# A change to a kernel

A Trainium2 kernel in raw Bass. Each change is traced through the code before it is run; then its result is given, and at the end why.

## The inputs

From the reference program:

~~~python
kernel_name = 'mk_vit_tower_cls_d2_tok_img1024_r4_6027a5'
~~~

The reference program's inputs, by name, type and shape:

~~~text
x: float32 [16, 64, 256, 4]
cls_tok: float32 [1, 1, 256]
L0_tok_Wq_w: float32 [64, 64]
L0_tok_Wq_b: float32 [64]
L0_tok_Wk_w: float32 [64, 64]
L0_tok_Wk_b: float32 [64]
L0_tok_Wv_w: float32 [64, 64]
L0_tok_Wv_b: float32 [64]
L0_tok_w_bias: float32 [256, 256]
L0_tok_out_w: float32 [256, 256]
L0_tok_out_b: float32 [256]
L0_tok_ln_g: float32 [256]
L0_tok_ln_b: float32 [256]
L0_tok_local_mask: bool [256, 256]
L0_attn_W_k: float32 [256, 256]
L0_attn_W_v: float32 [256, 256]
L0_attn_W_q: float32 [256, 256]
L0_ffn_gate_w: float32 [8, 256]
L0_ffn_gate_b: float32 [8]
L0_ffn_w1: float32 [8, 256, 1024]
L0_ffn_b1: float32 [8, 1024]
L0_ffn_w3: float32 [8, 256, 1024]
L0_ffn_b3: float32 [8, 1024]
L0_ffn_w2: float32 [8, 512, 256]
L0_ffn_b2: float32 [8, 256]
L0_ffn_sw1: float32 [256, 1024]
L0_ffn_sb1: float32 [1024]
L0_ffn_sw3: float32 [256, 1024]
L0_ffn_sb3: float32 [1024]
L0_ffn_sw2: float32 [512, 256]
L0_ffn_sb2: float32 [256]
L1_attn_W_Q: float32 [256, 256]
L1_attn_W_K: float32 [256, 256]
L1_attn_W_V: float32 [256, 256]
L1_attn_W_O: float32 [256, 256]
L1_ffn_w_gate: float32 [1024, 256]
L1_ffn_w_up: float32 [1024, 256]
L1_ffn_w_down: float32 [256, 1024]
~~~

## The kernel

This version passes the check below. Parts that the changes do not touch are left out, as marked.

~~~python
from contextlib import ExitStack
import concourse.bass as bass
from concourse import mybir
P = 128
D = 256
NB = 16
L = 256
C = 64
HT = 4
NT = 2 * NB + 2
CLS = 2 * NB
EPS = 1e-5
E = 8
# ... lines 14 to 21 stand in the diff
F32 = mybir.dt.float32
BF16 = mybir.dt.bfloat16
I32 = mybir.dt.int32
U8 = mybir.dt.uint8
U32 = mybir.dt.uint32
# ... lines 27 to 32 stand in the diff
    def round(self, n):
        assert self.k in (0, self.per), (self.k, self.per)
        self.base, self.k = n * self.per, 0
    def then_wait(self, instruction, passed=None):
        instruction.then_inc(self.sem, 1)
        self.k += 1
        value = self.base + self.k
        if passed:
            if not isinstance(value, int):
                value = self.engine.to_reg(value)
            self.engine.wait_ge(*passed)
        self.engine.wait_ge(self.sem, value)
class Memory:
    def __init__(self, nc, stack, prefix):
        self.nc, self.stack, self.prefix = nc, stack, prefix
    def sb(self, name, shape, dt=F32):
        return self.stack.enter_context(self.nc.sbuf_tensor(self.prefix + name, shape, dt))
    def ps(self, name, shape, dt=F32):
        return self.stack.enter_context(self.nc.psum_tensor(self.prefix + name, shape, dt))
    def sem(self, name):
        return self.nc.alloc_semaphore(self.prefix + name)
def over(ap, axis, count):
    a = ap.unsqueeze(axis)
    shape = list(a.shape)
    shape[axis] = count
    return a.broadcast_to(shape)
def tokenizer(nc, H, args):
    with ExitStack() as stack:
# ... lines 61 to 69 left out
        ident = m.sb("ident", [P, P])
# ... lines 71 to 91 left out
        zeroed = m.sem("zeroed")
# ... lines 93 to 113 left out
        block = stack.enter_context(nc.Block())
        @block.sync
        def _(sp):
# ... lines 117 to 123 left out
            sp.wait_ge(zeroed, 1)
            sp.dma_start(H[0:NB, CLS, :], args["cls_row"].partition_broadcast(NB)).then_inc(class_in, 16)
            def load(i, b, first):
                n = 2 * i + b
                if not first:
                    sp.wait_ge(qkv_done, n - 1)
                    sp.wait_ge(normed, n - 1)
                sp.dma_start(xa[b][:, :, :], args["tok_x"][bass.ds(n, 1)].rearrange(
                    "o c (h l) -> (o c) h l", h=HT)).then_inc(xa_in[b], 16)
                sp.dma_start(xr[b][:, :, :], args["tok_xr"][bass.ds(n, 1)].rearrange(
                    "o (s p) d -> (o p) s d", p=P)).then_inc(xr_in[b], 16)
# ... lines 135 to 141 left out
        def _(pool):
# ... lines 143 to 150 left out
            steps = Steps(pool, m.sem("pool_ln"), 2)
# ... lines 152 to 167 left out
        def _(pe):
# ... lines 169 to 180 left out
            def mixed(i, b):
                n = 2 * i + b
                pe.wait_ge(mix_done, n + 1)
                pe.wait_ge(exps_done, n + 1)
                for t in range(2):
                    for s in range(2):
                        last = nc.tensor.matmul(ps_nd[:, t, :, :], ew[:, s, t * P:(t + 1) * P],
                                                mix[:, s, :, :], start=s == 0, stop=s == 1)
                last.then_inc(nd_done, 1)
# ... lines 190 to 218 left out
        def _(act):
# ... lines 220 to 232 left out
            def copy(i, b):
                n = 2 * i + b
                act.wait_ge(yT_done, n + 1)
                nc.scalar.activation(yT[:, :, :], ps_yT[:, :, :], ACT.Copy).then_inc(yT_copied, 1)
# ... lines 237 to 246 left out
        def _(dve):
# ... lines 248 to 261 left out
            def gate(i, b):
# ... lines 263 to 298 left out
def recurrence(nc, H, xs, args):
    NBLK, BW = 32, 8
    U = 2 * NBLK + 1
    GROUPS = [(0, 33), (33, U)]
    with ExitStack() as stack:
        m = Memory(nc, stack, "rec_")
        w = m.sb("w", [P, 2, 3 * D])
        ident = m.sb("ident", [P, P])
        mhalf = m.sb("mhalf", [P, 2])
        eps = m.sb("eps", [P, 2])
        half = m.sb("half", [P, U])
# ... lines 310 to 312 left out
        xn = m.sb("xn", [P, 2, D])
        xT = m.sb("xT", [P, 2, 2 * P])
# ... lines 315 to 320 left out
        row = m.sb("row", [1, 3 * D])
        S = m.sb("S", [P, U, BW, BW])
# ... lines 323 to 334 left out
        ps_xT = m.ps("ps_xT", [P, 2, 2 * P])
# ... lines 336 to 348 left out
        xT_done = m.sem("xT_done")
        xT_copied = m.sem("xT_copied")
# ... lines 351 to 361 left out
        block = stack.enter_context(nc.Block())
        @block.sync
        def _(sp):
# ... lines 365 to 373 left out
            xs_v = xs[0:ROUTED * MT, :].rearrange("(p g r) d -> g p (r d)", p=P, r=8)
# ... lines 375 to 386 left out
        def _(pool):
# ... lines 388 to 409 left out
            def gate(i, b):
# ... lines 411 to 416 left out
                tiles = H[:, bass.ds(2 * n, 2), :]
# ... lines 418 to 436 left out
        def _(pe):
# ... lines 438 to 459 left out
        def _(act):
# ... lines 461 to 474 left out
            def gate(i, b):
# ... lines 476 to 505 left out
        def _(dve):
            stat_steps = Steps(dve, m.sem("dve_stat"), 1)
            ksq_steps = Steps(dve, m.sem("dve_ksq"), 1)
            kn_steps = Steps(dve, m.sem("dve_kn"), 3)
            pre_steps = [Steps(dve, m.sem(f"dve_pre{g}"), 4) for g in range(2)]
            post_steps = [Steps(dve, m.sem(f"dve_post{g}"), 1) for g in range(2)]
            def normalise(k, tiles):
# ... lines 513 to 515 left out
                stat_steps.then_wait(last, (state_zero, 1))
# ... lines 517 to 519 left out
                dve.wait_ge(xT_done, k)
# ... lines 521 to 525 left out
            def sums(n, b):
# ... lines 527 to 529 left out
                ksq_steps.then_wait(nc.vector.tensor_tensor(ksq[:, :, :], k, k, ALU.mult))
                nc.vector.tensor_reduce(ss[:, :], ksq[:, :, :], axis=AX.X, op=ALU.add).then_inc(ss_done, 1)
            def unit(n, b):
                kn_steps.round(n)
                dve.wait_ge(nrm_done, n + 1)
                kn_steps.then_wait(nc.vector.tensor_scalar(nrm[:, :], nrm[:, :], 1e-6, None, ALU.add))
                kn_steps.then_wait(nc.vector.reciprocal(rn[:, :], nrm[:, :]))
                kn_steps.then_wait(nc.vector.tensor_tensor(kn[b][:, :, :], kvq[b][:, 0], over(rn[:, :], 2, BW),
                                                           ALU.mult))
            def pre(n, b, g):
                lo, hi = GROUPS[g]
                steps = pre_steps[g]
# ... lines 542 to 544 left out
                steps.then_wait(nc.vector.tensor_tensor(t, s, over(k, 2, BW), ALU.mult))
                steps.then_wait(nc.vector.tensor_reduce(got[:, lo:hi], t, axis=AX.X, op=ALU.add))
                steps.then_wait(nc.vector.tensor_tensor(delta[:, lo:hi], kvq[b][:, 1, lo:hi], got[:, lo:hi],
                                                        ALU.subtract))
                steps.then_wait(nc.vector.tensor_tensor(t, over(delta[:, lo:hi], 3, BW), over(k, 2, BW), ALU.mult))
                nc.vector.tensor_tensor(s, s, t, ALU.add).then_inc(pre_done[g], 1)
            def post(i, b, g):
# ... lines 552 to 556 left out
                post_steps[g].then_wait(nc.vector.tensor_tensor(t, S[:, lo:hi], over(kvq[b][:, 2, lo:hi], 2, BW),
# ... lines 558 to 582 left out
            normalise(NB, lambda s: H[:, 2 * n + 2 + s, :])
# ... lines 584 to 586 left out
            post(NB // 2 - 1, 0, 1)
            unit(n + 1, 1)
            n = NB - 1
            pre(n, 1, 0)
# ... lines 591 to 597 stand in the diff
        mhalf = m.sb("mhalf", [P, 2])
        eps = m.sb("eps", [P, 2])
        ones = m.sb("ones", [P, P])
        earlier = m.sb("earlier", [P, P])
        gw = m.sb("gw", [P, 2, E])
        gb = m.sb("gb", [P, E])
# ... lines 604 to 610 stand in the diff
        mv = m.sb("mv", [P, 2, 2])
        rstd = m.sb("rstd", [P, 2])
        logits = m.sb("logits", [P, NT, E])
        top = m.sb("top", [P, NT])
        scores = m.sb("scores", [P, NT, E])
        biased = m.sb("biased", [P, NT, E])
        tied = m.sb("tied", [P, NT, E])
        chosen = [m.sb(f"chosen{k}", [P, NT, E]) for k in range(2)]
        taken = m.sb("taken", [P, NT, E])
        upto = m.sb("upto", [P, E, NT])
        one_row = m.sb("one_row", [P, NT])
        tiles_of = m.sb("tiles_of", [P, E])
        ends = m.sb("ends", [P, E])
        start = m.sb("start", [P, E])
        row = m.sb("row", [P, NT, E])
        tmp = m.sb("tmp", [P, NT, E])
        ended = m.sb("ended", [P, ROUTED, E])
        owner = m.sb("owner", [P, ROUTED])
        placef = m.sb("placef", [P, NT])
        ps_xT = m.ps("ps_xT", [P, 2, 2 * P])
        ps_lg = m.ps("ps_lg", [P, 2, E])
        ps_rank = m.ps("ps_rank", [P, NT, E])
        ps_total = m.ps("ps_total", [P, NT, E])
# ... lines 634 to 639 left out
        xT_done = m.sem("xT_done")
        xT_copied = m.sem("xT_copied")
        lg_done = m.sem("lg_done")
        lg_copied = m.sem("lg_copied")
        less_max = m.sem("less_max")
# ... lines 645 to 653 stand in the diff
        def _(sp):
            sp.dma_start(gw[:, :, :], args["gate_wT"].rearrange("(c p) e -> p c e", p=P)).then_inc(consts_in, 16)
            sp.dma_start(gb[:, :], args["gate_b"].partition_broadcast(P)).then_inc(consts_in, 16)
            sp.dma_start(earlier[:, :], args["earlier"]).then_inc(consts_in, 16)
# ... lines 658 to 667 stand in the diff
            nc.gpsimd.memset(eps[:, :], EPS).then_inc(consts, 1)
            nc.gpsimd.memset(ones[:, :], 1.0).then_inc(consts, 1)
            nc.gpsimd.memset(one_row[:, :], 1.0).then_inc(consts, 1)
            nc.gpsimd.memset(ident[:, :], 0.0).then_inc(consts, 1)
            pool.wait_ge(consts, 5)
            nc.gpsimd.affine_select(out=ident[:, :], in_=ident[:, :], compare_op=ALU.not_equal, fill=1.0,
                                    base=0, pattern=[[-1, P]], channel_multiplier=1).then_inc(ident_done, 1)
            steps = Steps(pool, m.sem("pool_rstd"), 1)
            with pool.Fori(0, PAIRS) as k:
                steps.round(k)
# ... lines 678 to 692 stand in the diff
            pe.wait_ge(consts_in, 6 * 16)
            with pe.Fori(0, PAIRS) as k:
                pe.wait_ge(xn_done, k + 1)
                for c in range(2):
                    for s in range(2):
                        last = nc.tensor.transpose(ps_xT[:, c, s * P:(s + 1) * P],
                                                   xp[:, s, c * P:(c + 1) * P], ident[:, :])
                last.then_inc(xT_done, 1)
                pe.wait_ge(xT_copied, k + 1)
# ... lines 702 to 712 left out
        def _(act):
            with act.Fori(0, PAIRS) as k:
                act.wait_ge(xn_done, k + 1)
                nc.scalar.activation(xn[:, bass.ds(2 * k, 2), :], xp[:, :, :], ACT.Copy)
                act.wait_ge(xT_done, k + 1)
                nc.scalar.activation(xT[:, :, :], ps_xT[:, :, :], ACT.Copy).then_inc(xT_copied, 1)
            act.wait_ge(less_max, 1)
            nc.scalar.activation(scores[:, :, :], scores[:, :, :], ACT.Exp).then_inc(exp_done, 1)
        @block.vector
        def _(dve):
            stat_steps = Steps(dve, m.sem("dve_stat"), 1)
            dve.sem_inc(lg_copied, 1)
            dve.wait_ge(consts_in, 6 * 16)
            with dve.Fori(0, PAIRS) as k:
# ... lines 727 to 729 left out
                stat_steps.then_wait(last, (consts_in, 6 * 16))
# ... lines 731 to 739 left out
                nc.vector.tensor_copy(logits[:, bass.ds(2 * k, 2), :], ps_lg[:, :, :]).then_inc(lg_copied, 1)
            one = Steps(dve, m.sem("dve_route"), 100)
            dve.wait_ge(lg_copied, PAIRS + 1)
            go = one.then_wait
# ... lines 744 to 774 left out
            go(v.tensor_tensor_scan(ends[:, :], one_row[:, 0:E], tiles_of[:, :], 0.0, ALU.mult, ALU.add))
            go(v.tensor_tensor(start[:, :], ends[:, :], tiles_of[:, :], ALU.subtract))
            go(v.tensor_scalar(start[:, :], start[:, :], float(MT), None, ALU.mult))
            go(v.tensor_tensor(row[:, :, :], upto[:, :, :].rearrange("p e t -> p t e"), ps_total[:, :, :],
                               ALU.subtract))
            go(v.tensor_tensor(row[:, :, :], row[:, :, :], ps_rank[:, :, :], ALU.add))
            go(v.tensor_tensor(row[:, :, :], row[:, :, :], over(start[:, :], 1, NT), ALU.add))
            for k in range(2):
                go(v.tensor_tensor(tmp[:, :, :], row[:, :, :], chosen[k][:, :, :], ALU.mult))
                go(v.tensor_reduce(placef[:, :], tmp[:, :, :], axis=AX.X, op=ALU.add))
                go(v.tensor_copy(place[k][:, :, 0], placef[:, :]))
# ... lines 786 to 805 stand in the diff
        gl = m.sb("gl", [P, 2, MT])
        glc = m.sb("glc", [P, 2, MT])
        th = m.sb("th", [P, MT])
# ... lines 809 to 820 stand in the diff
        x3_done = m.sem("x3_done")
        half_gate = m.sem("half_gate")
        th_done = m.sem("th_done")
        h_done = m.sem("h_done")
# ... lines 825 to 855 stand in the diff
            nc.gpsimd.memset(ident[:, :], 0.0).then_inc(zeroed, 1)
# ... lines 857 to 967 stand in the diff
                    .then_inc(half_gate, 1)
# ... lines 969 to 1034 stand in the diff
        m = Memory(nc, stack, "pj_")
        w = m.sb("w", [P, 2, 3 * D])
        cos = m.sb("cos", [P, 2, DH])
        sin = m.sb("sin", [P, 2, DH])
        ident = m.sb("ident", [P, P])
# ... lines 1040 to 1045 left out
        xT = m.sb("xT", [P, 2, 2 * P])
# ... lines 1047 to 1049 left out
        ps_xT = m.ps("ps_xT", [P, 2, 2 * P])
# ... lines 1051 to 1054 left out
        zeroed = m.sem("zeroed")
# ... lines 1056 to 1059 left out
        xT_done = m.sem("xT_done")
        xT_copied = m.sem("xT_copied")
# ... lines 1062 to 1064 left out
        added = m.sem("added")
# ... lines 1066 to 1069 left out
        PAIRS = NT // 2
        block = stack.enter_context(nc.Block())
        @block.sync
        def _(sp):
            sp.dma_start(w[:, :, :], args["att_w"].rearrange("(c p) n -> p c n", p=P)).then_inc(consts_in, 16)
            sp.dma_start(cos[:, :, :], args["rope_cos"].rearrange("(s p) j -> p s j", p=P)).then_inc(consts_in, 16)
            sp.dma_start(sin[:, :, :], args["rope_sin"].rearrange("(s p) j -> p s j", p=P)).then_inc(consts_in, 16)
            sp.wait_ge(v_copied, PAIRS + 1)
            sp.dma_start(vcls, qkv[0:NB, CLS, 2 * D:3 * D]).then_inc(vcls_out, 16)
            sp.wait_ge(vcls_out, 16)
        @block.gpsimd
        def _(pool):
            pool.sem_inc(added, 1)
            nc.gpsimd.memset(mhalf[:, :], -0.5).then_inc(consts, 1)
            nc.gpsimd.memset(eps[:, :], EPS).then_inc(consts, 1)
            nc.gpsimd.memset(ident[:, :], 0.0).then_inc(consts, 1)
# ... lines 1086 to 1088 left out
            nc.gpsimd.memset(kpad[:, :, :], 0.0).then_inc(zeroed, 1)
            nc.gpsimd.memset(class_keys[:, :, :, :], 0.0).then_inc(zeroed, 1)
            steps = Steps(pool, m.sem("pool_rstd"), 1)
            def root(k):
                steps.round(k)
                pool.wait_ge(var_done, k + 1)
                steps.then_wait(nc.gpsimd.tensor_tensor(rstd[:, :], mv[:, :, 1], eps[:, :], ALU.add))
                nc.gpsimd.tensor_tensor(rstd[:, :], rstd[:, :], mhalf[:, :], ALU.pow).then_inc(rstd_done, 1)
            root(0)
            with pool.Fori(0, PAIRS - 1) as k:
                root(k + 1)
                pool.wait_ge(turned, k + 2)
                nc.gpsimd.tensor_tensor(qkv[:, bass.ds(2 * k, 2), 0:2 * D], straight[:, :, :], crossed[:, :, :],
                                        ALU.add).then_inc(added, 1)
        @block.tensor
        def _(pe):
            pe.wait_ge(ident_done, 1)
            pe.wait_ge(consts_in, 3 * 16)
            with pe.Fori(0, PAIRS) as k:
# ... lines 1108 to 1112 left out
                last.then_inc(xT_done, 1)
                pe.wait_ge(xT_copied, k + 1)
# ... lines 1115 to 1127 left out
        def _(act):
# ... lines 1129 to 1148 left out
        def _(dve):
# ... lines 1150 to 1182 left out
def attention(nc, qkv, class_keys, vcls, args):
    G = AH // 4
    R = AH // 2
    QK = 0.25
    with ExitStack() as stack:
        m = Memory(nc, stack, "at_")
        ident = m.sb("ident", [P, P])
# ... lines 1190 to 1208 left out
        zeroed = m.sem("zeroed")
# ... lines 1210 to 1229 left out
        block = stack.enter_context(nc.Block())
        @block.sync
        def _(sp):
            sp.dma_start(vc[:, :], vcls[0:1, :].broadcast_to([P, D])).then_inc(vc_in, 16)
            with sp.Fori(1, NB) as n:
                sp.wait_ge(o_read, n + 1)
                sp.dma_start(vc[:, :], vcls[bass.ds(n, 1), :].broadcast_to([P, D])).then_inc(vc_in, 16)
        @block.gpsimd
        def _(pool):
# ... lines 1239 to 1254 left out
        def _(pe):
# ... lines 1256 to 1272 left out
            def turn(n, r):
                pe.wait_ge(exp_done, R * n + r + 2)
                pe.wait_ge(pT_copied, R * n + r + 1)
                for hh in range(2):
                    for c in range(3):
                        last = nc.tensor.transpose(ps_t[:, hh, c * P:(c + 1) * P],
                                                   pr[r % 2][:, hh, c * P:(c + 1) * P], ident[:, :])
                last.then_inc(pT_done, 1)
# ... lines 1281 to 1317 left out
        def _(act):
# ... lines 1319 to 1328 left out
            def sequence(n):
# ... lines 1330 to 1332 left out
                for r in range(R):
# ... lines 1334 to 1336 left out
                    for hh in range(2):
                        h = 2 * r + hh
                        nc.scalar.activation(pr[r % 2][:, hh, 0:P], ps_s[r % 2][:, hh, 0:P], ACT.Exp,
                                             bias=nmx[:, h, 0:1], scale=QK)
                        last = nc.scalar.activation(pr[r % 2][:, hh, P:3 * P], ps_s[r % 2][:, hh, P:3 * P], ACT.Exp,
                                                    bias=nmx[:, h, 1:2], scale=QK)
# ... lines 1343 to 1351 left out
        def _(dve):
# ... lines 1353 to 1356 left out
            def maxima(n, r):
# ... lines 1358 to 1361 left out
                mx_steps.then_wait(nc.vector.tensor_reduce(mx[:, two, 1], ps_s[r % 2][:, :, P:3 * P],
                                                           axis=AX.X, op=ALU.max))
# ... lines 1364 to 1405 left out
def bitlinear_ffn(nc, H, att, args, out):
    F = 1024
    FC = F // P
    with ExitStack() as stack:
        m = Memory(nc, stack, "ff_")
        ident = m.sb("ident", [P, P])
# ... lines 1412 to 1430 left out
        xn = m.sb("xn", [P, D])
# ... lines 1432 to 1437 left out
        half_gate = [m.sb(f"half_gate{b}", [P, 1]) for b in range(2)]
# ... lines 1439 to 1456 left out
        w_in = m.sem("w_in")
# ... lines 1458 to 1465 left out
        h_done = m.sem("h_done")
# ... lines 1467 to 1478 left out
        down_done = m.sem("down_done")
        res_done = m.sem("res_done")
        stored = [m.sem(f"stored{b}") for b in range(2)]
        block = stack.enter_context(nc.Block())
        @block.sync
        def _(sp):
            sp.dma_start(wf[:, :, :], args["ffn_gu"].rearrange("(c p) n -> p c n", p=P)).then_inc(w_in, 16)
            sp.dma_start(wdf[:, :, :], args["ffn_down"].rearrange("(c p) n -> p c n", p=P)).then_inc(w_in, 16)
            sp.dma_start(wo[:, :, :], args["att_wo"].rearrange("(c p) n -> p c n", p=P)).then_inc(w_in, 16)
            for b in range(2):
                sp.sem_inc(stored[b], 16)
            with sp.Fori(0, NB) as i:
                for b in range(2):
                    sp.wait_ge(res_done, 2 * i + b + 1)
                    sp.dma_start(out[bass.ds(i, 1), 1 + b * P:1 + (b + 1) * P, :].rearrange("o p d -> (o p) d"),
                                 res[b][:, :]).then_inc(stored[b], 16)
            sp.wait_ge(res_done, 2 * NB + 1)
            sp.dma_start(out[:, 0, :], res[0][0:NB, :]).then_inc(stored[0], 16)
            sp.wait_ge(stored[0], 16 * (NB + 2))
            sp.wait_ge(stored[1], 16 * (NB + 1))
        @block.gpsimd
        def _(pool):
# ... lines 1501 to 1509 left out
            steps = Steps(pool, m.sem("pool_rstd"), 1)
# ... lines 1511 to 1516 left out
        def _(pe):
# ... lines 1518 to 1536 left out
            def up(t):
                pe.wait_ge(xqT_copied, t + 1)
                pe.wait_ge(gu_read, t + 1)
                for j in range(4):
                    for c in range(2):
                        last = nc.tensor.matmul(ps_gu[:, j // 2, (j % 2) * 512:(j % 2) * 512 + 512], xqT[:, c, :],
                                                wq[:, c, j * 512:(j + 1) * 512], start=c == 0, stop=c == 1)
                last.then_inc(gu_done, 1)
            def down(t):
                pe.wait_ge(zq_done, t + 1)
                for c in range(FC):
                    last = nc.tensor.transpose(ps_zqT[:, c, :], zq[:, c * P:(c + 1) * P], ident16[:, :])
                last.then_inc(zqT_done, 1)
                pe.wait_ge(zqT_copied, t + 1)
                for c in range(FC):
                    last = nc.tensor.matmul(ps_d[:, :], zqT[:, c, :], wdq[:, c, :], start=c == 0, stop=c == FC - 1)
                last.then_inc(down_done, 1)
# ... lines 1554 to 1563 left out
        def _(act):
            def take(t, b):
                act.wait_ge(aoT_done, t)
                nc.scalar.activation(ao[b][:, :], att[:, bass.ds(t, 1), 0:D], ACT.Copy).then_inc(ao_copied, 1)
# ... lines 1568 to 1577 left out
            def down(t):
                act.wait_ge(zr_done, t + 1)
                nc.scalar.activation(zq[:, :], zr[:, :], ACT.Copy, bias=-MAGIC).then_inc(zq_done, 1)
            def copy_z(t):
                act.wait_ge(zqT_done, t + 1)
                nc.scalar.activation(zqT[:, :, :], ps_zqT[:, :, :], ACT.Copy).then_inc(zqT_copied, 1)
# ... lines 1584 to 1599 left out
        def _(dve):
            v = nc.vector
            setup = Steps(dve, m.sem("dve_setup"), 100)
            go = setup.then_wait
            dve.wait_ge(w_in, 3 * 16)
# ... lines 1605 to 1624 left out
            front_steps = Steps(dve, m.sem("dve_front"), 9)
            up_steps = Steps(dve, m.sem("dve_up"), 7)
            dve.sem_inc(gu_read, 1)
            def front(t, b):
                front_steps.round(t)
                go = front_steps.then_wait
                dve.wait_ge(h_done, t + 1)
# ... lines 1632 to 1644 left out
            def up(t, b):
                up_steps.round(t)
                go = up_steps.then_wait
# ... lines 1648 to 1659 left out
            def final(i, b):
                t = 2 * i + b
                dve.wait_ge(down_done, t + 1)
                dve.wait_ge(stored[b], 16 * i + 16)
# ... lines 1664 to 1666 left out
            with dve.Fori(0, NB) as i:
                for b in range(2):
                    t = 2 * i + b
                    up(t, b)
                    front(t + 1, 1 - b)
# ... lines 1672 to 1682 stand in the diff
            recurrence(nc, H, xs, args)
# ... lines 1684 to 1693 stand in the diff
            queries_keys_values(nc, H, qkv, class_keys, vcls, args)
            attention(nc, qkv, class_keys, vcls, args)
            bitlinear_ffn(nc, H, qkv, args, out)
def expert_rows(np, a):
    def up(w, sw):
        w = np.concatenate([w, sw[None]])
        return w.reshape(E + 1, 2, P, I, 2).transpose(0, 2, 1, 4, 3)
    def bias(b, sb):
        b = np.concatenate([b, sb[None]])
        return b.reshape(E + 1, I // P, P, 2).transpose(0, 2, 1, 3)
    w13 = np.stack([up(a["L0_ffn_w1"], a["L0_ffn_sw1"]), up(a["L0_ffn_w3"], a["L0_ffn_sw3"])], axis=3)
    w2 = np.concatenate([a["L0_ffn_w2"], a["L0_ffn_sw2"][None]]).reshape(E + 1, I // P, P, D).transpose(0, 2, 1, 3)
    b13 = np.stack([bias(a["L0_ffn_b1"], a["L0_ffn_sb1"]), bias(a["L0_ffn_b3"], a["L0_ffn_sb3"])], axis=3)
# ... lines 1707 to 1743 left out
    arrays, args = {}, {}
    for name, v in laid.items():
        arrays[name + "_dram"] = np.ascontiguousarray(v)
        args[name] = nc.dram_tensor(name + "_dram", v.shape, mybir.dt.from_np(v.dtype), kind="ExternalInput").ap()
# ... lines 1748 to 1751 left out
~~~

## The check

Each version is built for the chip and then run in the instruction-level simulator with its race detector on. The run must end, and the outputs must be finite and agree with the reference within bounds. A version can fail by a data race, a semaphore race, a deadlock, NaN or inf, wrong values, a read of memory that it has not written, or a refusal by the build. The simulator fills memory that was never written with NaN and refuses most reads of bytes that still belong to an earlier tile.

## Change 1, to the kernel above

~~~diff
--- before.py
+++ after.py
@@ -14,8 +14,7 @@
 I = 512
 MT = 256
 ROUTED = 2 * NB * (L + 1) // MT + E
-SHARED = NT * P // MT
-MTILES = ROUTED + SHARED
+EXPERT_COLS = 2 * 2 * 2 * I + I // P * D + I // P * 4
 AH = 16
 DH = D // AH
 MAGIC = 1.5 * 2 ** 23
@@ -27,6 +26,7 @@
 ALU = mybir.AluOpType
 ACT = mybir.ActivationFunctionType
 AX = mybir.AxisListType
+LAST = "E"
 class Steps:
     def __init__(self, engine, sem, per):
         self.engine, self.sem, self.per, self.base, self.k = engine, sem, per, 0, 0
@@ -591,7 +591,7 @@
             pre(n, 1, 1)
             post(NB // 2 - 1, 1, 0)
             post(NB // 2 - 1, 1, 1)
-def route(nc, H, xs, place, share, whose, args):
+def route(nc, H, xn, place, share, whose, shared_w, args):
     with ExitStack() as stack:
         m = Memory(nc, stack, "rt_")
         ident = m.sb("ident", [P, P])
@@ -604,7 +604,6 @@
         first_wins = m.sb("first_wins", [P, E])
         is_token = m.sb("is_token", [P, NT])
         tile_no = m.sb("tile_no", [P, ROUTED])
-        xn = m.sb("xn", [P, NT, D])
         xp = m.sb("xp", [P, 2, D])
         xT = m.sb("xT", [P, 2, 2 * P])
         stats = m.sb("stats", [P, 2, 6])
@@ -645,9 +644,7 @@
         exp_done = m.sem("exp_done")
         taken_done = m.sem("taken_done")
         ranks_done = m.sem("ranks_done")
-        placed = m.sem("placed")
-        shared_out = m.sem("shared_out")
-        rows_out = m.sem("rows_out")
+        shared_w_in = m.sem("shared_w_in")
         PAIRS = NT // 2
         block = stack.enter_context(nc.Block())
         @block.sync
@@ -658,10 +655,8 @@
             sp.dma_start(first_wins[:, :], args["first_wins"].partition_broadcast(P)).then_inc(consts_in, 16)
             sp.dma_start(is_token[:, :], args["is_token"]).then_inc(consts_in, 16)
             sp.dma_start(tile_no[:, :], args["tile_no"].partition_broadcast(P)).then_inc(consts_in, 16)
-            sp.wait_ge(xT_copied, PAIRS)
-            sp.dma_start(xs[ROUTED * MT:MTILES * MT, :].rearrange("(t p) d -> p t d", p=P), xn[:, :, :])\
-                .then_inc(shared_out, 16)
-            sp.wait_ge(shared_out, 16)
+            sp.dma_start(shared_w[:, :], args["experts"][E]).then_inc(shared_w_in, 16)
+            sp.wait_ge(shared_w_in, 16)
         @block.gpsimd
         def _(pool):
             nc.gpsimd.memset(mhalf[:, :], -0.5).then_inc(consts, 1)
@@ -678,15 +673,6 @@
                 pool.wait_ge(var_done, k + 1)
                 steps.then_wait(nc.gpsimd.tensor_tensor(rstd[:, :], mv[:, :, 1], eps[:, :], ALU.add))
                 nc.gpsimd.tensor_tensor(rstd[:, :], rstd[:, :], mhalf[:, :], ALU.pow).then_inc(rstd_done, 1)
-            pool.wait_ge(placed, 1)
-            pool.wait_ge(xT_copied, PAIRS)
-            for t in range(CLS + 1):
-                n = P if t < CLS else NB
-                for k in range(2):
-                    pool.indirect_dma_start(
-                        out=xs, out_offset=bass.IndirectOffsetOnAxis(ap=place[k][0:n, t, :], axis=0),
-                        in_=xn[0:n, t, :], in_offset=None).then_inc(rows_out, 16)
-            pool.wait_ge(rows_out, 16 * 2 * (CLS + 1))
         @block.tensor
         def _(pe):
             pe.wait_ge(ident_done, 1)
@@ -786,20 +772,61 @@
             go(v.tensor_tensor(ended[:, :, :], over(tile_no[:, :], 2, E), over(ends[:, :], 1, ROUTED), ALU.is_ge))
             go(v.tensor_reduce(owner[:, :], ended[:, :, :], axis=AX.X, op=ALU.add))
             go(v.tensor_scalar(owner[:, :], owner[:, :], float(E - 1), None, ALU.min))
-            go(v.tensor_copy(whose[:, 0:ROUTED], owner[0:1, :]))
-            v.memset(whose[:, ROUTED:MTILES], E).then_inc(placed, 1)
-def experts(nc, xs, ys, whose, args):
+            v.tensor_copy(whose[:, :], owner[0:1, :])
+class Tile:
+    def __init__(self, n, b, g=None, u=None, i=None, gap=None):
+        self.n, self.b, self.g, self.i, self.gap = n, b, g, i, gap
+        self.shared = i is not None
+        self.w = 2 if self.shared else u
+        self.row = None if self.shared else 2 * g + u
+def experts(nc, H, xn, xs, ys, place, share, whose, shared_w, args):
+    SHARED = NT // 2
+    MIXED = 8
+    GROUPS = ROUTED // 2
+    LEAD = 4
+    TRAIL = SHARED - LEAD - MIXED
+    assert ROUTED % 2 == 0 and MIXED % 2 == 0 and LEAD % 2 == 0 and TRAIL > 1
+    TOKEN_TILES = CLS + 1
+    RING = 8
+    def lead(i):
+        return Tile(i, i % 2, i=i)
+    def mixed(q):
+        tiles = []
+        for half in range(2):
+            n, g = LEAD + 6 * q + 3 * half, 2 * q + half
+            tiles += [Tile(n, half, g=g, u=0, gap=3), Tile(n + 1, 1 - half, g=g, u=1, gap=3),
+                      Tile(n + 2, half, i=LEAD + g)]
+        return tiles
+    def plain(g, gap=2):
+        n = LEAD + MIXED + 2 * g
+        return [Tile(n, 0, g=g, u=0, gap=gap), Tile(n + 1, 1, g=g, u=1, gap=gap)]
+    def trail(k):
+        n = LEAD + MIXED + 2 * GROUPS + k
+        return Tile(n, k % 2, i=LEAD + MIXED + k)
+    def all_tiles(engine, tile):
+        def run(tiles, before, after):
+            tiles = [before] + tiles + [after]
+            for k in range(1, len(tiles) - 1):
+                tile(tiles[k - 1], tiles[k], tiles[k + 1])
+        run([lead(i) for i in range(LEAD)], None, mixed(0)[0])
+        run(mixed(0), lead(LEAD - 1), mixed(1)[0])
+        with engine.Fori(1, MIXED // 2) as q:
+            run(mixed(q), mixed(q - 1)[-1], mixed(q + 1)[0])
+        run(plain(MIXED, 3), mixed(MIXED // 2 - 1)[-1], plain(MIXED + 1)[0])
+        with engine.Fori(MIXED + 1, GROUPS - 1) as g:
+            run(plain(g), plain(g - 1)[-1], plain(g + 1)[0])
+        run(plain(GROUPS - 1), plain(GROUPS - 2)[-1], trail(0))
+        run([trail(k) for k in range(TRAIL)], plain(GROUPS - 1)[-1], None)
     CH = I // P
     W13 = 2 * 2 * 2 * I
-    COLS = W13 + CH * D + CH * 4
     with ExitStack() as stack:
         m = Memory(nc, stack, "ex_")
         ident = m.sb("ident", [P, P])
-        wt = [m.sb(f"wt{b}", [P, COLS]) for b in range(2)]
+        wt = [m.sb(f"wt{u}", [P, EXPERT_COLS]) for u in range(2)] + [shared_w]
         w13 = [w[:, 0:W13].rearrange("p (c w g i) -> p c w g i", c=2, w=2, g=2) for w in wt]
         w2 = [w[:, W13:W13 + CH * D].rearrange("p (h d) -> p h d", h=CH) for w in wt]
-        b13 = [w[:, W13 + CH * D:COLS].rearrange("p (h w g) -> p h w g", h=CH, w=2) for w in wt]
-        b2 = [m.sb(f"b2{b}", [P, D]) for b in range(2)]
+        b13 = [w[:, W13 + CH * D:EXPERT_COLS].rearrange("p (h w g) -> p h w g", h=CH, w=2) for w in wt]
+        b2 = [m.sb(f"b2{u}", [P, D]) for u in range(3)]
         xrow = [m.sb(f"xrow{b}", [P, 2, D]) for b in range(2)]
         xT = [m.sb(f"xT{b}", [P, 2, MT]) for b in range(2)]
         x3 = m.sb("x3", [P, 2, MT])
@@ -809,12 +836,16 @@
         gate = m.sb("gate", [P, MT])
         hT = [m.sb(f"hT{b}", [P, CH, MT]) for b in range(2)]
         yrow = [m.sb(f"yrow{b}", [P, 2, D]) for b in range(2)]
+        routed = m.sb("routed", [P, RING, 2, D])
         ps_xT = m.ps("ps_xT", [P, 2, MT])
         ps_up = [m.ps(f"ps_up{b}", [P, 2, 2, MT]) for b in range(2)]
         ps_y = m.ps("ps_y", [P, 2, D])
         ident_done = m.sem("ident_done")
-        w_in = [m.sem(f"w_in{b}") for b in range(2)]
+        rows_out = m.sem("rows_out")
+        shared_b2_in = m.sem("shared_b2_in")
+        w_in = [m.sem(f"w_in{u}") for u in range(2)]
         x_in = [m.sem(f"x_in{b}") for b in range(2)]
+        x_taken = m.sem("x_taken")
         xT_done = m.sem("xT_done")
         xT_copied = m.sem("xT_copied")
         up_done = m.sem("up_done")
@@ -825,31 +856,32 @@
         down_done = m.sem("down_done")
         y_copied = m.sem("y_copied")
         y_out = [m.sem(f"y_out{b}") for b in range(2)]
+        gathered = [m.sem(f"gathered{s}") for s in range(RING)]
+        added = m.sem("added")
         xs_v = xs.rearrange("(j s p) d -> j p s d", s=2, p=P)
         ys_v = ys.rearrange("(j s p) d -> j p s d", s=2, p=P)
-        J = MTILES
-        assert J % 2 == 1
         block = stack.enter_context(nc.Block())
         @block.sync
         def _(sp):
-            def load(i, b, first):
-                j = 2 * i + b
-                e = sp.value_load(whose[0:1, bass.ds(j, 1)], min_val=0, max_val=E)
+            sp.dma_start(b2[2][:, :], args["experts_b2"][E:E + 1, :].broadcast_to([P, D])).then_inc(shared_b2_in, 16)
+            def load(before, t, after):
+                if t.shared:
+                    return
+                first = isinstance(t.g, int) and t.g == 0
+                e = sp.value_load(whose[0:1, bass.ds(t.row, 1)], min_val=0, max_val=E - 1)
                 if not first:
-                    sp.wait_ge(down_done, j - 1)
-                    sp.wait_ge(y_copied, j)
-                sp.dma_start(xrow[b][:, :, :], xs_v[bass.ds(j, 1)].rearrange("o p s d -> (o p) s d"))\
-                    .then_inc(x_in[b], 16)
-                sp.dma_start(wt[b][:, :], args["experts"][bass.ds(e, 1)].rearrange("o p n -> (o p) n"))\
-                    .then_inc(w_in[b], 16)
-                sp.dma_start(b2[b][:, :], args["experts_b2"][bass.ds(e, 1), :].broadcast_to([P, D]))\
-                    .then_inc(w_in[b], 16)
-            load(0, 0, True)
-            load(0, 1, True)
-            with sp.Fori(1, J // 2) as i:
-                load(i, 0, False)
-                load(i, 1, False)
-            load(J // 2, 0, False)
+                    sp.wait_ge(xT_done, t.n - 1)
+                sp.dma_start(xrow[t.b][:, :, :], xs_v[bass.ds(t.row, 1)].rearrange("o p s d -> (o p) s d"))\
+                    .then_inc(x_in[t.b], 16)
+                if not first:
+                    sp.wait_ge(down_done, t.n - t.gap + 1)
+                    sp.wait_ge(y_copied, t.n - t.gap + 2)
+                sp.dma_start(wt[t.w][:, :], args["experts"][bass.ds(e, 1)].rearrange("o p n -> (o p) n"))\
+                    .then_inc(w_in[t.w], 16)
+                sp.dma_start(b2[t.w][:, :], args["experts_b2"][bass.ds(e, 1), :].broadcast_to([P, D]))\
+                    .then_inc(w_in[t.w], 16)
+            sp.wait_ge(rows_out, 16 * 2 * TOKEN_TILES)
+            all_tiles(sp, load)
         @block.gpsimd
         def _(pool):
             zeroed = m.sem("zeroed")
@@ -857,111 +889,122 @@
             pool.wait_ge(zeroed, 1)
             nc.gpsimd.affine_select(out=ident[:, :], in_=ident[:, :], compare_op=ALU.not_equal, fill=1.0,
                                     base=0, pattern=[[-1, P]], channel_multiplier=1).then_inc(ident_done, 1)
+            for t in range(TOKEN_TILES):
+                n = P if t < CLS else NB
+                for k in range(2):
+                    pool.indirect_dma_start(
+                        out=xs, out_offset=bass.IndirectOffsetOnAxis(ap=place[k][0:n, t, :], axis=0),
+                        in_=xn[0:n, t, :], in_offset=None).then_inc(rows_out, 16)
+            for b in range(2):
+                pool.wait_ge(y_out[b], 16 * (GROUPS + 1))
+            for t in range(TOKEN_TILES):
+                n = P if t < CLS else NB
+                if t >= RING:
+                    pool.wait_ge(added, t - RING + 1)
+                for k in range(2):
+                    pool.indirect_dma_start(
+                        out=routed[0:n, t % RING, k, :], out_offset=None, in_=ys,
+                        in_offset=bass.IndirectOffsetOnAxis(ap=place[k][0:n, t, :], axis=0))\
+                        .then_inc(gathered[t % RING], 16)
         @block.tensor
         def _(pe):
-            def turn(i, b):
-                j = 2 * i + b
-                pe.wait_ge(x_in[b], 16 * i + 16)
+            def turn(t):
+                if t.shared:
+                    pe.wait_ge(x_taken, t.i + 1)
+                else:
+                    pe.wait_ge(x_in[t.b], 16 * t.g + 16)
                 for c in range(2):
                     for s in range(2):
                         last = nc.tensor.transpose(ps_xT[:, c, s * P:(s + 1) * P],
-                                                   xrow[b][:, s, c * P:(c + 1) * P], ident[:, :])
+                                                   xrow[t.b][:, s, c * P:(c + 1) * P], ident[:, :])
                 last.then_inc(xT_done, 1)
-            def up(i, b, h, first):
-                j = 2 * i + b
+            def up(t, h, first):
                 if h == 0:
-                    pe.wait_ge(w_in[b], 32 * i + 32)
-                    pe.wait_ge(xT_copied, j + 1)
+                    if not t.shared:
+                        pe.wait_ge(w_in[t.w], 32 * t.g + 32)
+                    pe.wait_ge(xT_copied, t.n + 1)
                 if not first:
-                    pe.wait_ge(half_gate, 4 * j + h - 1)
+                    pe.wait_ge(half_gate, 4 * t.n + h - 1)
                 for w in range(2):
-                    for g in range(2):
+                    for k in range(2):
                         for c in range(2):
-                            last = nc.tensor.matmul(ps_up[h % 2][:, w, g, :],
-                                                    w13[b][:, c, w, g, h * P:(h + 1) * P], xT[b][:, c, :],
+                            last = nc.tensor.matmul(ps_up[h % 2][:, w, k, :],
+                                                    w13[t.w][:, c, w, k, h * P:(h + 1) * P], xT[t.b][:, c, :],
                                                     start=c == 0, stop=c == 1)
                 last.then_inc(up_done, 1)
-            def down(i, b):
-                j = 2 * i + b
-                pe.wait_ge(h_done, 4 * j + 4)
-                pe.wait_ge(y_copied, j + 1)
+            def down(t):
+                pe.wait_ge(h_done, 4 * t.n + 4)
+                pe.wait_ge(y_copied, t.n + 1)
                 for s in range(2):
                     for h in range(CH):
-                        last = nc.tensor.matmul(ps_y[:, s, :], hT[b][:, h, s * P:(s + 1) * P], w2[b][:, h, :],
+                        last = nc.tensor.matmul(ps_y[:, s, :], hT[t.b][:, h, s * P:(s + 1) * P], w2[t.w][:, h, :],
                                                 start=h == 0, stop=h == CH - 1)
                 last.then_inc(down_done, 1)
-            def tile(i, b, first=False, last=False):
-                up(i, b, 0, first)
-                if not first:
-                    down(i - 1 + b, 1 - b)
-                up(i, b, 1, first)
-                up(i, b, 2, False)
-                up(i, b, 3, False)
-                if not last:
-                    turn(i + b, 1 - b)
+            def tile(before, t, after):
+                up(t, 0, before is None)
+                if before:
+                    down(before)
+                up(t, 1, before is None)
+                if after:
+                    turn(after)
+                up(t, 2, False)
+                up(t, 3, False)
             pe.wait_ge(ident_done, 1)
-            turn(0, 0)
-            tile(0, 0, first=True)
-            with pe.Fori(0, J // 2 - 1) as i:
-                tile(i, 1)
-                tile(i + 1, 0)
-            tile(J // 2 - 1, 1)
-            tile(J // 2, 0, last=True)
-            down(J // 2, 0)
+            turn(lead(0))
+            all_tiles(pe, tile)
+            down(trail(TRAIL - 1))
         @block.scalar
         def _(act):
-            def copy(i, b):
-                j = 2 * i + b
-                act.wait_ge(xT_done, j + 1)
-                nc.scalar.activation(xT[b][:, :, :], ps_xT[:, :, :], ACT.Copy).then_inc(xT_copied, 1)
-            def chunk(i, b, h, first):
-                q = 4 * (2 * i + b) + h
+            def copy(t):
+                act.wait_ge(xT_done, t.n + 1)
+                nc.scalar.activation(xT[t.b][:, :, :], ps_xT[:, :, :], ACT.Copy).then_inc(xT_copied, 1)
+            def chunk(t, h, first):
+                q = 4 * t.n + h
                 act.wait_ge(up_done, q + 1)
                 if not first:
                     act.wait_ge(half_gate, q)
-                for g in range(2):
-                    last = nc.scalar.activation(x3[:, g, :], ps_up[h % 2][:, 1, g, :], ACT.Identity,
-                                                bias=b13[b][:, h, 1, g:g + 1])
+                for k in range(2):
+                    last = nc.scalar.activation(x3[:, k, :], ps_up[h % 2][:, 1, k, :], ACT.Identity,
+                                                bias=b13[t.w][:, h, 1, k:k + 1])
                 last.then_inc(x3_done, 1)
                 act.wait_ge(half_gate, q + 1)
                 nc.scalar.activation(th[:, :], glc[:, 0, :], ACT.Tanh, scale=1.702).then_inc(th_done, 1)
-            def store(i, b):
-                j = 2 * i + b
-                act.wait_ge(y_copied, j + 2)
-                act.dma_start(ys_v[bass.ds(j, 1)].rearrange("o p s d -> (o p) s d"), yrow[b][:, :, :])\
-                    .then_inc(y_out[b], 16)
-            def tile(i, b, first=False, last=False):
+            def store(t):
+                act.wait_ge(y_copied, t.n + 2)
+                act.dma_start(ys_v[bass.ds(t.row, 1)].rearrange("o p s d -> (o p) s d"), yrow[t.b][:, :, :])\
+                    .then_inc(y_out[t.b], 16)
+            def take(t):
+                nc.scalar.activation(xrow[t.b][:, :, :], xn[:, bass.ds(2 * t.i, 2), :], ACT.Copy).then_inc(x_taken, 1)
+            def tile(before, t, after):
                 for h in range(CH):
-                    chunk(i, b, h, first and h == 0)
-                    if h == 2 and not first:
-                        store(i - 1 + b, 1 - b)
-                if not last:
-                    copy(i + b, 1 - b)
+                    chunk(t, h, before is None and h == 0)
+                    if h == 0 and after and after.shared:
+                        take(after)
+                    if h == 1 and after:
+                        copy(after)
+                    if h == 2 and before and not before.shared:
+                        store(before)
             for b in range(2):
                 act.sem_inc(y_out[b], 16)
-            copy(0, 0)
-            tile(0, 0, first=True)
-            with act.Fori(0, J // 2 - 1) as i:
-                tile(i, 1)
-                tile(i + 1, 0)
-            tile(J // 2 - 1, 1)
-            tile(J // 2, 0, last=True)
-            store(J // 2, 0)
-            act.wait_ge(y_out[0], 16 * (J // 2 + 2))
-            act.wait_ge(y_out[1], 16 * (J // 2 + 1))
+            take(lead(0))
+            copy(lead(0))
+            all_tiles(act, tile)
         @block.vector
         def _(dve):
             head_steps = Steps(dve, m.sem("dve_head"), 1)
             tail_steps = Steps(dve, m.sem("dve_tail"), 1)
+            shared_added = m.sem("shared_added")
+            routed_added = m.sem("routed_added")
             dve.sem_inc(y_copied, 1)
-            def chunk(i, b, h):
-                q = 4 * (2 * i + b) + h
+            dve.wait_ge(shared_b2_in, 16)
+            def chunk(t, h):
+                q = 4 * t.n + h
                 head_steps.round(q)
                 tail_steps.round(q)
                 dve.wait_ge(x3_done, q + 1)
-                for g in range(2):
-                    last = nc.vector.scalar_tensor_tensor(gl[:, g, :], ps_up[h % 2][:, 0, g, :],
-                                                          b13[b][:, h, 0, g:g + 1], x3[:, g, :], ALU.add, ALU.mult)
+                for k in range(2):
+                    last = nc.vector.scalar_tensor_tensor(gl[:, k, :], ps_up[h % 2][:, 0, k, :],
+                                                          b13[t.w][:, h, 0, k:k + 1], x3[:, k, :], ALU.add, ALU.mult)
                 head_steps.then_wait(last)
                 nc.vector.tensor_scalar(glc[:, 0, :], gl[:, 0, :], 7.0, 0.5, ALU.min, ALU.mult)
                 nc.vector.tensor_scalar(glc[:, 1, :], gl[:, 1, :], -7.0, 7.0, ALU.max, ALU.min)\
@@ -969,66 +1012,45 @@
                 dve.wait_ge(th_done, q + 1)
                 tail_steps.then_wait(nc.vector.scalar_tensor_tensor(gate[:, :], th[:, :], 1.0, glc[:, 0, :],
                                                                     ALU.add, ALU.mult))
-                nc.vector.scalar_tensor_tensor(hT[b][:, h, :], glc[:, 1, :], 1.0, gate[:, :],
+                nc.vector.scalar_tensor_tensor(hT[t.b][:, h, :], glc[:, 1, :], 1.0, gate[:, :],
                                                ALU.add, ALU.mult).then_inc(h_done, 1)
-            def copy_y(i, b):
-                j = 2 * i + b
-                dve.wait_ge(down_done, j + 1)
-                dve.wait_ge(y_out[b], 16 * i + 16)
-                nc.vector.tensor_tensor(yrow[b][:, :, :], ps_y[:, :, :], over(b2[b][:, :], 1, 2), ALU.add)\
-                    .then_inc(y_copied, 1)
-            def tile(i, b, first=False):
+            def copy_y(t):
+                dve.wait_ge(down_done, t.n + 1)
+                if not t.shared:
+                    dve.wait_ge(y_out[t.b], 16 * t.g + 16)
+                    nc.vector.tensor_tensor(yrow[t.b][:, :, :], ps_y[:, :, :], over(b2[t.w][:, :], 1, 2), ALU.add)\
+                        .then_inc(y_copied, 1)
+                    return
+                n, s = (NB, 1) if isinstance(t.i, int) and 2 * t.i == CLS else (P, 2)
+                h = H[0:n, bass.ds(2 * t.i, s), :]
+                nc.vector.tensor_tensor(h, h, ps_y[0:n, 0:s, :], ALU.add).then_inc(y_copied, 1)
+                dve.wait_ge(y_copied, t.n + 2)
+                nc.vector.tensor_tensor(h, h, over(b2[2][0:n, :], 1, s), ALU.add).then_inc(shared_added, 1)
+            def add_routed(t):
+                n = P if t < CLS else NB
+                h = H[0:n, t, :]
+                dve.wait_ge(gathered[t % RING], 32 * (t // RING + 1))
+                dve.wait_ge(shared_added, t // 2 + 1)
+                nc.vector.scalar_tensor_tensor(h, routed[0:n, t % RING, 0, :], share[0][0:n, t:t + 1], h,
+                                               ALU.mult, ALU.add).then_inc(routed_added, 1)
+                dve.wait_ge(routed_added, t + 1)
+                nc.vector.scalar_tensor_tensor(h, routed[0:n, t % RING, 1, :], share[1][0:n, t:t + 1], h,
+                                               ALU.mult, ALU.add).then_inc(added, 1)
+            tokens = iter(range(TOKEN_TILES))
+            each = -(-TOKEN_TILES // (4 * (TRAIL - 1) + 1))
+            def tile(before, t, after):
+                ending = t.shared and isinstance(t.i, int) and t.i > SHARED - TRAIL
                 for h in range(CH):
-                    chunk(i, b, h)
-                    if h == 1 and not first:
-                        copy_y(i - 1 + b, 1 - b)
-            tile(0, 0, first=True)
-            with dve.Fori(0, J // 2 - 1) as i:
-                tile(i, 1)
-                tile(i + 1, 0)
-            tile(J // 2 - 1, 1)
-            tile(J // 2, 0)
-            copy_y(J // 2, 0)
-def combine(nc, H, ys, place, share):
-    with ExitStack() as stack:
-        m = Memory(nc, stack, "cb_")
-        N = CLS + 1
-        routed = [m.sb(f"routed{k}", [P, N, D]) for k in range(2)]
-        shared = m.sb("shared", [P, N, D])
-        zeroed = m.sem("zeroed")
-        gathered = m.sem("gathered")
-        shared_in = m.sem("shared_in")
-        added = m.sem("added")
-        block = stack.enter_context(nc.Block())
-        @block.sync
-        def _(sp):
-            sp.dma_start(shared[:, :, :], ys[ROUTED * MT:ROUTED * MT + N * P, :].rearrange("(t p) d -> p t d", p=P))\
-                .then_inc(shared_in, 16)
-        @block.gpsimd
-        def _(pool):
-            for t in range(N):
-                n = P if t < CLS else NB
-                for k in range(2):
-                    pool.indirect_dma_start(
-                        out=routed[k][0:n, t, :], out_offset=None, in_=ys,
-                        in_offset=bass.IndirectOffsetOnAxis(ap=place[k][0:n, t, :], axis=0)).then_inc(gathered, 16)
-        @block.vector
-        def _(dve):
-            steps = Steps(dve, added, 3)
-            dve.wait_ge(shared_in, 16)
-            dve.wait_ge(gathered, 16 * 2 * N)
-            def add(t, n):
-                at = bass.ds(t, 1)
-                h = H[0:n, at, :]
-                steps.then_wait(nc.vector.tensor_tensor(h, h, shared[0:n, at, :], ALU.add))
-                for k in range(2):
-                    steps.then_wait(nc.vector.scalar_tensor_tensor(h, routed[k][0:n, at, :], share[k][0:n, at], h,
-                                                                   ALU.mult, ALU.add))
-            with dve.Fori(0, CLS) as t:
-                steps.round(t)
-                add(t, P)
-            steps.round(CLS)
-            add(CLS, NB)
+                    chunk(t, h)
+                    if h == 1 and before:
+                        copy_y(before)
+                    if ending:
+                        for token_tile, _ in zip(tokens, range(each)):
+                            add_routed(token_tile)
+            all_tiles(dve, tile)
+            copy_y(trail(TRAIL - 1))
+            for token_tile in tokens:
+                add_routed(token_tile)
 def queries_keys_values(nc, H, qkv, class_keys, vcls, args):
     G = AH // 4
     with ExitStack() as stack:
@@ -1672,11 +1694,22 @@
                     final(i, b)
             up(CLS, 0)
             final(NB, 0)
+def store(nc, H, out):
+    with ExitStack() as stack:
+        stored = nc.alloc_semaphore("dump_stored")
+        block = stack.enter_context(nc.Block())
+        @block.sync
+        def _(sp):
+            for s in range(2):
+                sp.dma_start(out[:, 1 + s * P:1 + (s + 1) * P, :].rearrange("n p d -> p n d"),
+                             H[:, s:2 * NB:2, :]).then_inc(stored, 16)
+            sp.dma_start(out[:, 0, :], H[0:NB, CLS, :]).then_inc(stored, 16)
+            sp.wait_ge(stored, 48)
 def build(nc, args, out):
     with ExitStack() as stack:
         H = stack.enter_context(nc.sbuf_tensor("H", [P, NT, D], F32))
-        xs = nc.dram_tensor("xs_dram", (MTILES * MT, D), F32).ap()
-        ys = nc.dram_tensor("ys_dram", (MTILES * MT, D), F32).ap()
+        xs = nc.dram_tensor("xs_dram", (ROUTED * MT, D), F32).ap()
+        ys = nc.dram_tensor("ys_dram", (ROUTED * MT, D), F32).ap()
         vcls = nc.dram_tensor("vcls_dram", (NB, D), F32).ap()
         with nc.cleanup_on_exit():
             tokenizer(nc, H, args)
@@ -1684,10 +1717,14 @@
         with nc.cleanup_on_exit(), ExitStack() as moe:
             place = [moe.enter_context(nc.sbuf_tensor(f"place{k}", [P, NT, 1], U32)) for k in range(2)]
             share = [moe.enter_context(nc.sbuf_tensor(f"share{k}", [P, NT], F32)) for k in range(2)]
-            whose = moe.enter_context(nc.sbuf_tensor("whose", [1, MTILES], I32))
-            route(nc, H, xs, place, share, whose, args)
-            experts(nc, xs, ys, whose, args)
-            combine(nc, H, ys, place, share)
+            whose = moe.enter_context(nc.sbuf_tensor("whose", [1, ROUTED], I32))
+            xn = moe.enter_context(nc.sbuf_tensor("xn", [P, NT, D], F32))
+            shared_w = moe.enter_context(nc.sbuf_tensor("shared_w", [P, EXPERT_COLS], F32))
+            route(nc, H, xn, place, share, whose, shared_w, args)
+            experts(nc, H, xn, xs, ys, place, share, whose, shared_w, args)
+        if LAST == "C":
+            store(nc, H, out)
+            return
         with ExitStack() as att:
             qkv = att.enter_context(nc.sbuf_tensor("qkv", [P, NT, 3 * D], F32))
             class_keys = att.enter_context(nc.sbuf_tensor("class_keys", [P, AH // 4, 4, NB], F32))
~~~

### Trace

1. Hunks in order.
- Constants: SHARED and MTILES go; EXPERT_COLS = 4096 + 1024 + 16 = 5136. LAST is "E".
- route: xn becomes a caller's buffer. The scatters into xs, the `placed` wait and the shared store go. SP now loads shared_w and waits for it.
- experts: new schedule of lead, mixed, plain and trail tiles; wt and b2 have three entries; there is a new ring `routed`; scatter and gather move to Pool here; semaphores x_taken, gathered, added and rows_out are new.
- SP load, PE turn/up/down, ACT take/store and DVE copy_y/add_routed are rewritten. combine is removed.
- A `store` helper sits behind LAST == "C" and is unused. xs and ys shrink to ROUTED*MT rows.

2. Numbers. ROUTED = 8224 // 256 + 8 = 40, GROUPS = 20, SHARED = 17, TRAIL = 5.
- Lead: n 0..3 with b 0,1,0,1.
- mixed(0): n=4 b0 g0 u0; n=5 b1 g0 u1; n=6 b0 i=4; n=7 b1 g1 u0; n=8 b0 g1 u1; n=9 b1 i=5.
- mixed(3) ends at n=27, b1, i=11.
- plain(8) is n=28,29; plain(19) is n=50,51.
- Trail: n=52..56, i=12..16, b 0,1,0,1,0.

The numbering is continuous and b alternates throughout.

3. Space. Outside experts: H 34816, xn 34816, shared_w 20544 and about 700 for the small ones. Inside: wt 41088, b2 3072, xrow, xT and yrow 12288, hT 8192, x3, gl and glc 6144, th and gate 2048, routed 16384, ident 512. The total is near 180600 bytes against about 208 KiB, so there is room. The PSUM tensors do not change.

4. Weights: is wt[u] overwritten too early? The load waits `down_done, t.n - t.gap + 1`. For g=1, u=0, n=7, gap 3: down_done >= 5, so tile 4, the last user of wt[0], is done. For g=8, n=28, gap 3: the last user is n=25 (g=7, u=0), and the wait is 26. For g=9, n=30, gap 2: the wait is 29, which covers tile 28. b2 is covered by y_copied >= n-gap+2, with its initial 1. For g=0 wt[0] and wt[1] have no earlier user, because shared tiles use wt[2]. Weights hold.

5. Token rows: is xrow[b] overwritten too early? The buffers are `xrow = [... for b in range(2)]`, and shared tiles use the same two: `nc.scalar.activation(xrow[t.b][:, :, :], xn[...])`. Normally the load waits `xT_done, t.n - 1`: for n=7 that is 6, so tile 5, the last user of xrow[1], is transposed. For n=8 it is 7, covering shared tile 6. For n=30 it is 29, covering tile 28.

6. The first group differs: `first = isinstance(t.g, int) and t.g == 0` skips that wait for n=4 (b0) and n=5 (b1). Those are not the first users of xrow: lead tiles 0 and 2 use xrow[0], and 1 and 3 use xrow[1]. SP's only waits before the loads are `sp.wait_ge(rows_out, 16 * 2 * TOKEN_TILES)` = 1056 and the value_load. Could rows_out order them? It is raised by Pool's scatters, which read xn and place and write xs. Before them Pool waits only on `zeroed`. No ACT or PE instruction of a lead tile raises anything Pool or SP has waited on.

7. The other direction: does take(lead(2)) follow the load? ACT runs it after chunk 0 of tile 1, waiting on up_done and half_gate, never on x_in[0]. PE's turn(lead(2)) waits `x_taken, 3` only. x_in[0] >= 16 is awaited first by turn of n=4, which runs in tile 3. Thus the DMA write to xrow[0] for n=4 is unordered with ACT's writes in take(lead(0)) and take(lead(2)) and with PE's transposes of tiles 0 and 2. The same holds for n=5 and xrow[1] with tiles 1 and 3. If the 66 scatters finish late the values survive, but nothing enforces that. This is a data race on both buffers.

8. ACT take against earlier readers: take(n=6) into xrow[0] follows chunk 0 of tile 5, that is up_done 21. PE transposed tile 4 within tile 3, before that. Closed by PE order, where matmuls complete in program order.

9. xT and ps_xT: turn(after) now sits after up(t,1). The earlier contents of ps_xT were copied, since up(t,0) waited `xT_copied, t.n + 1`. xT[after.b] was last read by tile n-1's ups, complete before xT_done rises. These hold.

10. Output path. y_out[b] starts at 16 and each group stores once per b, giving 16*21 at the end, exactly Pool's wait. copy_y for g waits 16*g+16, which covers the g-1 store. The last store, of n=51, is issued in trail(0) at h=2, before any DVE wait on gathered, which begins in trail(1). No deadlock appears there.

11. add_routed: each = ceil(33/17) = 2. In trail(4) at h=3, t is 30 and 31, needing shared_added >= 16; copy_y of i=15 ran at h=1, making 16. t=32 runs after copy_y(i=16), needing 17. Ring: the gather for t=8 waits added >= 1, and gathered[0] >= 64 is reached only by both DMAs of that round. The two read-modify-writes of H are separated by the routed_added wait. The slice `share[0][0:n, t:t+1]` is a legal [n,1] scalar.

12. SP progress: load of n=5 needs nothing, and load of n=7 needs down_done 5, produced in tile 5, whose data is already loaded. No cycle.

13. Weighing: shapes, space, counts and the tail close. What remains is the missing xT_done wait for g=0, a pair of accesses unordered on every schedule by semaphores. Wrong values would need early-landing rows. A race report on xrow is expected first.

Verdict before the run: it fails with a data race (chance of passing: 6 in 100).

### Result

The version failed with a data race.

~~~text
RaceCondition: Single-core race (core 0)
WRITE(ex_xrow0) without proper synchronization with prior op READ(ex_xrow0) which is PE instruction #795, but this WRITE is only synchronized with PE instructions through #730. The current op is SDMA packets on HWDGE queue of SP (qSPDynamicHW) engines 0,1,2,3,4,5,6,7,8,9,10,11,12,13,14,15 (#64 on engine 0).
Prior Instruction I-2339 :  PE Matmult wait:S[ex_x_taken]>=3 out=[dt.float32@ex_ps_xT_set:[[512, 128], [1, 128]]] in=[dt.float32@ex_ident_set:[[128, 128], [1, 128]], dt.float32@ex_xrow0_set:[[512, 128], [1, 128]]] start_tensor_calc=True stop_tensor_calc=True is_transpose=True tile_size=(128, 128) tile_position=(0, 0) 
Current Instruction I-1426 :  SP DMACopy out=[dt.float32@ex_xrow0_set:[[512, 128], [256, 2], [1, 256]]] in=[dt.float32@xs_dram_set:[[256, 128], [32768, 2], [1, 256]]] queue=qSPDynamicHW mode=Copy oob_is_err=True cce_op=AluOpType.bypass single_packet=False ant_dge_precooked=True  update:S[ex_x_in0]+=16
~~~

## Trying a fix

Steps 6 and 7 found it. I-2339, PE #795, waits x_taken>=3, so it is turn(lead(2)) reading ex_xrow0; I-1426 is SP's DMA for n=4, raising ex_x_in0. The xT_done wait must hold for g=0 too; that also mends n=5 on xrow[1].

~~~diff
--- before.py
+++ after.py
@@ -870,6 +870,5 @@
                 first = isinstance(t.g, int) and t.g == 0
                 e = sp.value_load(whose[0:1, bass.ds(t.row, 1)], min_val=0, max_val=E - 1)
-                if not first:
-                    sp.wait_ge(xT_done, t.n - 1)
+                sp.wait_ge(xT_done, t.n - 1)
                 sp.dma_start(xrow[t.b][:, :, :], xs_v[bass.ds(t.row, 1)].rearrange("o p s d -> (o p) s d"))\
                     .then_inc(x_in[t.b], 16)
~~~

The loads of n=4 and n=5 now wait xT_done >= 3 and >= 4, so tiles 2 and 3 are transposed, and ACT's takes precede those. Both counts come from turns in lead tiles 1 and 2, which need no loaded row, so no cycle arises. Weight loads of g=0 rightly stay free, their buffers being fresh. The remaining risk is a fault in the gather and add tail that the early stop hid; the printed counts there close. Chance of passing: 87 in 100.

The patched version deadlocked.

~~~text
DeadlockException: Deadlock detected!
simulate(): machine quiescent with 39 timeline(s) still parked — deadlock:
  core 0 I-2104: parked on SemWait { wait: SyncWait { sync_type: semaphore, id: 145, ant_name: Some("ex_added"), wait_mode: sem_ge_imm, wait_value: Some(3), wait_reg: None }, receive_overhead_ns: 8 }
  core 0 I-3707: parked on DeviceAcquire { device: Engine { engine: PE, component: WAIT_STAGE }, role: OTHER, parts: DeviceParts { mask: 65535, mode: 0 } }
  core 0 I-3707: parked on SemWait { wait: SyncWait { sync_type: semaphore, id: 130, ant_name: Some("ex_half_gate"), wait_mode: sem_ge_imm, wait_value: Some(215), wait_reg: None }, receive_overhead_ns: 29 }
  core 0 I-3708: parked on DeviceAcquire { device: Engine { engine: PE, component: WAIT_STAGE }, role: OTHER, parts: DeviceParts { mask: 65535, mode: 0 } }
[cut]
~~~

### A second try, on top of the first

The first fault is gone: the run passes the xrow loads and stops in the tail, on a second fault it hid. Pool (I-2104) waits ex_added>=3, its wait for t=10, so two tiles were added. PE (I-3707) waits half_gate 215, for n=54 h=0, so DVE is held in tile 53 before chunk 2. The line at fault is `zip(tokens, range(each))`: zip draws from tokens before finding the range empty. After tiles 0 and 1 at h=0 it drops 2. At h=1, add_routed(3) raises routed_added to 3, then waits for 4. DVE stops there, so Pool and PE starve. Step 11 assumed consecutive tiles. The range must be drawn from first; the counts are right for consecutive tiles. No other printed line shares an iterator this way.

~~~diff
--- before.py
+++ after.py
@@ -1045,5 +1045,5 @@
                         copy_y(before)
                     if ending:
-                        for token_tile, _ in zip(tokens, range(each)):
+                        for _, token_tile in zip(range(each), tokens):
                             add_routed(token_tile)
             all_tiles(dve, tile)
~~~

With the range drawn first, trail(1) to trail(4) add tiles 0 to 31, two per chunk, and the loop after them adds 32. Then routed_added >= t + 1 matches the increments, and added frees each ring slot. Tile 31 needs shared_added 16, which copy_y of i=15 gives at h=1; tile 32 needs 17, given by the last copy_y. No space or semaphore is added. The unrun rest of the tail and the later blocks remain a risk. Chance of passing: 91 in 100.

The patched version passed the check.

The run confirms both patches together; no run had the `zip` swap alone, and the patched version was not run on a chip. They cure both faults: the row loads of n=4 and n=5 wait for their buffers' last lead readers. Given up is the loading of those rows before the lead tiles 2 and 3 are transposed. SP issues in order, so the weight and `b2` loads of g=0 now sit behind these waits as well; they stay free only of waits of their own. The first forecast's "the printed counts there close" is false: `routed_added` stops at 3 against 4. The printed code shows no other place to mend.

## Why change 1 failed

A skipped first wait is safe only while the load is its buffer's first user or something else orders it after the earlier uses. Before the change it was the first user: SP's loads alone filled `xrow`, shared tiles included, and j = 0 and 1 came first. The Trainium skill's page "Trainium Architecture — The Big Picture" calls unsynced concurrent access to the same memory a real hazard. A chip is exposed: an early DMA replaces tile 2's rows, or a late `take` replaces tile 4's. Whether its timing does so is not run.

The second rule: where each increment adds 1, a wait for a count needs that many increments, so a counter that rises once per tile and is waited on by tile index must see every index up to the one awaited. `zip` draws from its arguments left to right, and what it drew before one ended is lost. This happens while the instructions are generated, so the program itself lacks those tiles.

The trace in hindsight. The verdict was right. Steps 6 and 7 decided it, reaching the reported buffer, semaphore and engines.

Step 11 is false: "in trail(4) at h=3, t is 30 and 31". With `zip(tokens, range(each))`, 2, 5, ..., 32 are lost, 11 of 33. Tokens 30 and 31 would fall at i=15, h=2, and "t=32 runs after copy_y(i=16)" never happens. Step 13 is false in "the tail close" for the same reason, and step 10's "No deadlock appears there" looked only at the start of that tail.

The first result settles that `rows_out` does not order the load behind the lead tiles.

To carry over. When new tiles are scheduled ahead of a loop and share its buffers, check that any wait skipped for the "first" load is still unneeded, buffer by buffer. When `zip` draws from a shared iterator, check which argument is pulled first.
